# A change to a kernel

A Trainium2 kernel in Tile for eight cores. Each change is traced through the code before it is run; then its result is given, and at the end why.

## The inputs

From the reference program:

~~~python
kernel_name = 'mk_sandwich_d1_jaxref_r8_547120'
~~~

The reference program's inputs, by name, type and shape, before any split over the cores:

~~~text
L0_attn_hidden_states: bfloat16 [1, 1024, 512]
L0_attn_in_proj_w: bfloat16 [18560, 512]
L0_attn_conv_w: bfloat16 [10240, 1, 4]
L0_attn_conv_b: bfloat16 [10240]
L0_attn_dt_bias: bfloat16 [128]
L0_attn_A_log: bfloat16 [128]
L0_attn_D: bfloat16 [128]
L0_attn_norm_w: bfloat16 [8192]
L0_attn_out_proj_w: bfloat16 [512, 8192]
L0_ffn_w_gate: bfloat16 [1376, 512]
L0_ffn_w_up: bfloat16 [1376, 512]
L0_ffn_w_down: bfloat16 [512, 1376]
~~~

## The kernel

This version passes the check below.

~~~python
import numpy as np
import ml_dtypes
import concourse.tile as tile
import concourse.bass as bass
from concourse import mybir
BF = mybir.dt.bfloat16
F32 = mybir.dt.float32
I32 = mybir.dt.int32
AF = mybir.ActivationFunctionType
OP = mybir.AluOpType
ALL = [list(range(8))]
PSUM = bass.MemoryType.PSUM
EIGHT = ("core_a", "core_b", "hbm")
NC = 8
H = 16
EPS = 1e-5
MAGIC = 12582912.0
NI = 11
NDIAG = (2, 1)
EARLY = [0, 1, 2, 3]
POOLD = (1, 2, 3)
CT_ = 0.5 - 2.0 ** -17
def input_shard_spec():
    return {
        "L0_attn_dt_bias": (EIGHT,),
        "L0_attn_A_log": (EIGHT,),
        "L0_attn_D": (EIGHT,),
        "L0_attn_norm_w": (EIGHT,),
        "L0_attn_out_proj_w": (None, EIGHT),
        "L0_ffn_w_gate": (EIGHT, None),
        "L0_ffn_w_up": (EIGHT, None),
        "L0_ffn_w_down": (EIGHT, None),
    }
def _consts():
    ident = np.eye(128, dtype=np.float32)
    sel = np.zeros((128, 240), np.float32)
    for p in range(128):
        sel[p, 112 + p % 16] = 1.0
    mov = np.zeros((128, 4, 128), np.float32)
    vb = np.zeros((128, 4, 32), np.float32)
    for j in range(4):
        for s in range(3):
            vb[:, j, 12 + s] = 1.0
            for h in range(4):
                mov[32 * j + 4 * s + h, h, :] = 1.0
    pen_s = np.zeros((4, 32, 128), np.float32)
    pen_m = np.zeros((4, 32, 4, 128), np.float32)
    for b in range(32):
        for i in range(4):
            pen_s[:, b, 4 * b + i] = 2.0 ** (36 * i)
            if i < 3:
                pen_m[:, b, :, 4 * b + i] = -(2.0 ** (14 - 36 * (i + 1)))
        pen_m[:, b, :, 0:4 * b] = -(2.0 ** 17)
    cat = np.concatenate([ident, sel, pen_m.reshape(128, 512), vb.reshape(128, 128), pen_s.reshape(128, 128),
                          mov.reshape(128, 512)], axis=1)
    tri = np.triu(np.ones((128, 128), np.float32))
    return cat.astype(ml_dtypes.bfloat16), np.concatenate([tri, np.ones((128, 128), np.float32)], axis=1)
def kernel(tc, ins, outs):
    nc = tc.nc
    v, sc, gp, pe, sy = nc.vector, nc.scalar, nc.gpsimd, nc.tensor, nc.sync
    x_d = ins["L0_attn_hidden_states"]
    w_d = ins["L0_attn_in_proj_w"]
    cw_d = ins["L0_attn_conv_w"]
    cb_d = ins["L0_attn_conv_b"]
    out_d = outs[0]
    cbf, cf32 = _consts()
    cbf_d = nc.inline_tensor(cbf, name="cst_bf")
    cf_d = nc.inline_tensor(cf32, name="cst_f32")
    from contextlib import ExitStack
    with ExitStack() as es:
        P1 = es.enter_context(tc.tile_pool(name="one", bufs=1))
        PW = es.enter_context(tc.tile_pool(name="work", bufs=2))
        PX = es.enter_context(tc.tile_pool(name="px", bufs=5))
        PLm = es.enter_context(tc.tile_pool(name="plm", bufs=8))
        PM = es.enter_context(tc.tile_pool(name="pm", bufs=8, space=PSUM))
        ph1 = ExitStack()
        PB = ph1.enter_context(tc.tile_pool(name="ph1", bufs=1))
        PC = ph1.enter_context(tc.tile_pool(name="cacc", bufs=8))
        def mt():
            return PM.tile([128, 512], F32, name="m", tag="m")
        def tt():
            return mt()[:].bitcast(BF)
        pid = sy.partition_id()
        ET = mybir.EngineType
        ms = ExitStack()
        ms.enter_context(tc.manual_schedule())
        xo = PW.tile([128, 512], BF, name="xo", tag="z")
        sy.dma_start(out=xo[:], in_=x_d[0, :, :].rearrange("(h t) d -> h t d", h=2)[:, bass.ds(pid * 64, 64), :])
        cst = P1.tile([128, 1136], BF, name="cst")
        sc.dma_start(out=cst[:, 0:128], in_=cbf_d[:, 0:128])
        ident = cst[:, 0:128]
        sel = cst[:, 128:368]
        pen_m = cst[:, 368:880]
        vbc = cst[:, 880:1008]
        pen_s = cst[:, 1008:1136]
        sm = P1.tile([128, 3, 16], BF, name="sm")
        for i, n in enumerate(("dt_bias", "A_log", "D")):
            sc.dma_start(out=sm[:, i, :], in_=ins["L0_attn_" + n][:].unsqueeze(0).to_broadcast([128, 16]))
        sc.preload_act_table_set("natural_log_exp_and_others")
        sc.dma_start(out=cst[:, 128:1136], in_=cbf_d[:, 128:1136])
        apid = sc.partition_id()
        cwb = PB.tile([128, 10, 4], BF, name="cwb")
        cbb = PB.tile([128, 10], BF, name="cbb")
        for (j0, n, r0) in ((8, 1, apid * 128 + 8192), (9, 1, apid * 128 + 9216), (0, 8, apid * 1024)):
            sc.dma_start(out=cwb[:, j0:j0 + n, :], in_=cw_d[bass.ds(r0, 128 * n), :, :].rearrange("(t p) o k -> p t (o k)", p=128))
            sc.dma_start(out=cbb[:, j0:j0 + n], in_=cb_d[bass.ds(r0, 128 * n)].rearrange("(t p) -> p t", p=128))
        cf = P1.tile([128, 256], F32, name="cf")
        tri, ones = cf[:, 0:128], cf[:, 128:256]
        natw = P1.tile([128, 18, 512], BF, name="natw", tag="WgT")
        slot = [0]
        def load_w(row0, n):
            t = natw[:, slot[0]:slot[0] + 2, :]
            slot[0] += 2
            sy.dma_start(out=t[:, 0:n, :], in_=w_d[bass.ds(row0, 128 * n), :].rearrange("(t p) d -> p t d", p=128))
            return t
        nat = {}
        nat["bc"] = natw[:, 16:18, :]
        sy.dma_start(out=nat["bc"][:, 0, :], in_=w_d[bass.ds(pid * 128 + 16384, 128), :])
        sy.dma_start(out=nat["bc"][:, 1, :], in_=w_d[bass.ds(pid * 128 + 17408, 128), :])
        ndt = PW.tile([16, 512], BF, name="ndt", tag="xw")
        sy.dma_start(out=ndt[:], in_=w_d[bass.ds(pid * 16 + 18432, 16), :])
        nat["x0"] = load_w(pid * 1024 + 8192, 2)
        nat["x1"] = load_w(pid * 1024 + 8192 + 256, 2)
        nwb = PB.tile([128, 8], BF, name="nwb")
        def stats(src, n, nm):
            st = PW.tile([128, v.BN_STATS_DIM], F32, name="st" + nm, tag="st")
            mv = PW.tile([128, v.BN_AGGR_DIM], F32, name="mv" + nm, tag="mv")
            v.bn_stats(st[0:n, :], src)
            v.bn_aggr(mv[0:n, :], st[0:n, :])
            return mv
        mhalf = P1.tile([128, 1], F32, name="mhalf")
        v.memset(mhalf[:], -0.5)
        oneb = P1.tile([128, 1], BF, name="oneb")
        v.memset(oneb[:], 1.0)
        def rstd(out, var):
            v.tensor_scalar(out, var, EPS, None, OP.add)
            return gp.tensor_tensor(out, out, mhalf[0:out.shape[0], :], OP.pow)
        junk = mt()
        for _ in range(31):
            pe.matmul(junk[:, 0:128], ident, ident, start=True, stop=True)
        mv = stats(xo[:], 128, "a")
        rs = PW.tile([128, 1], F32, name="rs", tag="rs")
        first_pow = rstd(rs[:], mv[:, 1:2])
        ho = PW.tile([128, 512], BF, name="ho", tag="z")
        first_ho = v.tensor_scalar(ho[:], xo[:], mv[:, 0:1], rs[:], OP.subtract, OP.mult)
        pt = tt()
        for k in range(4):
            pe.transpose(pt[:, 128 * k:128 * k + 128], ho[:, 128 * k:128 * k + 128], ident)
        hTms = [PW.tile([128, 256], BF, name="hTm%d" % h, tag="xw") for h in range(2)]
        hTm = hTms[1]
        for h in range(2):
            first_hTm = v.tensor_copy(hTms[h][:].rearrange("p (k t) -> p k t", k=4),
                                      pt[:, 0:512].rearrange("p (k t) -> p k t", k=4)[:, :, 64 * h:64 * h + 64])
        hTs = [PB.tile([128, 8, 256], BF, name="hT%d" % h) for h in range(2)]
        with tc.collective(replica_groups=ALL, shared_outs=[t[:] for t in hTs], sems=2) as cc:
            incs_ = [cc.remote_dma_broadcast_einops(hTs[h][:], hTms[h][:], remote_sem=cc.sems[h],
                                                    repeat="R p f -> S p R f") for h in range(2)]
            for h in range(2):
                cc.wait_inc(cc.sems[h], incs_[h], acquire=[hTs[h][:]])
        hTv = [t[:].rearrange("p r (k t) -> p r k t", k=4) for t in hTs]
        gate_d = nc.dram_tensor("gate_d", [1, 1], BF)
        sy.dma_start(out=gate_d[:, :], in_=hTm[0:1, 0:1])
        nat["x2"] = load_w(pid * 1024 + 8192 + 512, 2)
        sy.dma_start(out=cf[:], in_=cf_d[:, :])
        nat["x3"] = load_w(pid * 1024 + 8192 + 768, 2)
        for i in range(4):
            nat["g%d" % i] = load_w(pid * 1024 + 256 * i, 2)
        sy.dma_start(out=nwb[:], in_=ins["L0_attn_norm_w"][:].rearrange("(t p) -> p t", p=128))
        cw = P1.tile([128, 10, 4], F32, name="cw")
        cb = P1.tile([128, 10], F32, name="cb")
        nw = P1.tile([128, 8], F32, name="nw")
        smf = P1.tile([128, 3, 16], F32, name="smf")
        DI = P1.tile([128, 16, 128], BF, name="DI")
        vbig = PB.tile([128, 8, 128], BF, name="vbig", tag="dg")
        Dl = P1.tile([128, 16], BF, name="Dl")
        sc.copy(smf[:], sm[:])
        gp.tensor_copy(vbig[:], vbc.unsqueeze(1).to_broadcast([128, 8, 128]))
        WT = PB.tile([128, 18, 4, 128], BF, name="WT")
        def wtrans(src, j, n, eng):
            p = tt()
            for t in range(n):
                for k in range(4):
                    pe.transpose(p[:, (t * 4 + k) * 128:(t * 4 + k + 1) * 128], src[:, t, 128 * k:128 * k + 128], ident)
            dst = WT[:, j:j + n, :, :].rearrange("p a k c -> p (a k c)")
            if eng:
                sc.copy(dst, p[:, 0:n * 512])
            else:
                v.tensor_copy(dst, p[:, 0:n * 512])
        def wx(i, eng):
            wtrans(nat["x%d" % i], 2 * i, 2, eng)
        def wg(i, eng):
            wtrans(nat["g%d" % i], 10 + 2 * i, 2, eng)
        xpre = PB.tile([128, 10, 516], BF, name="xpre")
        halo = PB.tile([128, 10, 3], BF, name="halo")
        v.memset(xpre[:, :, 0:3], 0.0)
        BT = PB.tile([128, 512], BF, name="BT")
        CT = P1.tile([128, 1024], BF, name="CT")
        Btok = P1.tile([128, 8, 128], BF, name="Btok")
        xtok = {}
        Gm = P1.tile([128, 8, 128], BF, name="Gm")
        acc = {}
        def proj(j, hf):
            ps = mt()
            for k in range(4):
                pe.matmul(ps[:], WT[:, j, k, :], hTv[hf][:, :, k, :], start=(k == 0), stop=(k == 3))
            return ps
        def UP(j, hf):
            ps = proj(j, hf)
            sc.copy(xpre[:, j, 3:515], ps[:])
        def UC(j, hf, part=(0, 4)):
            k0 = 0 if j >= 8 else NDIAG[hf]
            if part[0] == 0:
                if j >= 8:
                    acc[j, hf] = BT[:] if j == 8 else CT[:, 512 * hf:512 * hf + 512]
                else:
                    acc[j, hf] = PC.tile([128, 512], BF, name="ca", tag="ca")[:]
            a = acc[j, hf]
            for k in range(max(k0, part[0]), part[1]):
                if k == k0:
                    v.tensor_scalar(a, xpre[:, j, k:k + 512], cw[:, j, k:k + 1], cb[:, j:j + 1], OP.mult, OP.add)
                else:
                    v.scalar_tensor_tensor(a, xpre[:, j, k:k + 512], cw[:, j, k:k + 1], a, OP.mult, OP.add)
        WdtT = PB.tile([128, 4, 16], BF, name="WdtT")
        p = tt()
        for k in range(4):
            pe.transpose(p[:, 16 * k:16 * k + 16], ndt[:, 128 * k:128 * k + 128], ident[0:16, 0:16])
        v.tensor_copy(WdtT[:].rearrange("p k c -> p (k c)"), p[:, 0:64])
        wtrans(nat["bc"], 8, 2, 0)
        wx(0, 0)
        v.tensor_copy(cw[:, 8:10, :], cwb[:, 8:10, :])
        v.tensor_copy(cb[:, 8:10], cbb[:, 8:10])
        Aneg = P1.tile([128, 16], F32, name="Aneg")
        sc.activation(Aneg[:], smf[:, 1, :], AF.Exp)
        v.tensor_scalar(Aneg[:], Aneg[:], -1.0, None, OP.mult)
        wx(1, 1)
        def keep(k, src):
            junk = mt()
            w = src.shape[-1]
            for _ in range(k):
                pe.matmul(junk[:, 0:w], ident, src, start=True, stop=True)
        UP(8, 0)
        pd = mt()
        for c in range(NC):
            for k in range(4):
                for b in range(2):
                    pe.matmul(pd[64 * b:64 * b + 64, 16 * c:16 * c + 16], hTv[c // 4][:, 2 * (c % 4) + b, k, :],
                              WdtT[:, k, :], start=(k == 0), stop=(k == 3))
        def small(nm):
            return (P1 if nm in ("dec", "wdt") else PB).tile([128, 128], F32, name=nm)
        def c8(t):
            return t[:].rearrange("p (c h) -> p c h", c=8)
        dtr, dta, dtv, adt = small("dtr"), small("dta"), small("dtv"), small("adt")
        acs, tot, dec, wdt, vv = (small(n) for n in ("acs", "tot", "dec", "wdt", "vv"))
        UC(8, 0, (0, 1))
        v.tensor_tensor(c8(dtr), pd[:, 0:128].rearrange("p (c h) -> p c h", c=8),
                        smf[:, 0, :].unsqueeze(1).to_broadcast([128, 8, 16]), OP.add)
        v.tensor_copy(Dl[:], smf[:, 2, :])
        UC(8, 0, (1, 2))
        sc.activation(dta[:], dtr[:], AF.Abs)
        sc.activation(dta[:], dta[:], AF.Exp, scale=-1.0)
        sc.activation(dta[:], dta[:], AF.Ln, bias=1.0)
        v.scalar_tensor_tensor(dtv[:], dtr[:], 0.0, dta[:], OP.max, OP.add)
        v.tensor_tensor(c8(adt), c8(dtv), Aneg[:].unsqueeze(1).to_broadcast([128, 8, 16]), OP.mult)
        v.tensor_scalar(vv[:], dtv[:], 1e-30, None, OP.max)
        UC(8, 0, (2, 3))
        UP(9, 0)
        UP(0, 0)
        sc.copy(cw[:, 0:8, :], cwb[:, 0:8, :])
        sc.copy(cb[:, 0:8], cbb[:, 0:8])
        wx(2, 1)
        pa = mt()
        pe.matmul(pa[:, 0:128], tri, adt[:], start=True, stop=True)
        pe.matmul(pa[:, 128:256], ones, adt[:], start=True, stop=True)
        sc.activation(vv[:], vv[:], AF.Ln)
        stat = PB.tile([128, 8, 128], BF, name="stat")
        acs3 = PB.tile([128, 3, 128], BF, name="acs3")
        mov = P1.tile([128, 8, 512], BF, name="mov", tag="gate1")
        for j in range(4):
            sy.dma_start(out=mov[32 * j:32 * j + 12, :, :],
                         in_=cbf_d[32 * j:32 * j + 12, 1136:1648].unsqueeze(1).to_broadcast([12, 8, 512]))
        n1, n2 = [], []
        def FWL():
            for nm in ("L0_ffn_w_gate", "L0_ffn_w_up"):
                t = PW.tile([128, 2, 512], BF, name="n1", tag="cu")
                sy.dma_start(out=t[:, 0, :], in_=ins[nm][0:128, :])
                sy.dma_start(out=t[0:44, 1, :], in_=ins[nm][128:172, :])
                n1.append(t)
            t = PW.tile([64, 1376], BF, name="n2", tag="state")
            sy.dma_start(out=t[:], in_=ins["L0_ffn_w_down"][:, :])
            n2.append(t)
        def split(src, put, eng, nm, hook=None):
            cur = src
            for s in range(3):
                put(s, cur)
                if hook:
                    hook(s)
                if s < 2:
                    nb = PW.tile([128, 128], BF, name="nb", tag="nb") if nm == "a" else Btok[:, 7, :]
                    nr = PW.tile([128, 128], F32, name="nr", tag="nr") if nm == "a" else (dtr, dta)[s]
                    eng.tensor_copy(nb[:], cur[:])
                    eng.tensor_tensor(nr[:], cur[:], nb[:], OP.subtract)
                    cur = nr
        def put_v(s, cur):
            gp.tensor_copy(vbig[:].rearrange("p c (j r) -> p c j r", j=4)[:, :, :, 4 * s:4 * s + 4],
                          cur[:].rearrange("p (c j h) -> p c j h", c=8, j=4))
        def put_a(s, cur):
            v.tensor_copy(acs3[:, s, :].rearrange("p (j c h) -> p c j h", c=8, j=4),
                          cur[:].rearrange("p (c j h) -> p c j h", c=8, j=4))
        def fill(i):
            if i < 2:
                UP(i + 1, 0)
        v.tensor_copy(acs[:], pa[:, 0:128])
        gp.tensor_tensor(vv[:], vv[:], acs[:], OP.subtract)
        split(acs, put_a, v, "a", fill)
        UC(8, 0, (3, 4))
        p = tt()
        for i in range(3):
            pe.transpose(p[:, 128 * i:128 * i + 128], acs3[:, i, :], ident)
        aT = PB.tile([128, 3, 128], BF, name="aT")
        v.tensor_copy(aT[:].rearrange("p s l -> p (s l)"), p[:, 0:384])
        aD = nc.dram_tensor("aD", [128, 3, 128], BF)
        sy.dma_start(out=aD[:, :, :], in_=aT[:])
        for j in range(4):
            sy.dma_start(out=mov[32 * j + 12:32 * j + 15, :, :].rearrange("s c (h l) -> s (c h) l", h=4),
                         in_=aD[32 * j:32 * j + 32, :, :].rearrange("a s l -> s a l"))
        FWL()
        UC(9, 0, (0, 1))
        split(vv, put_v, gp, "v")
        v.tensor_copy(tot[:], pa[:, 128:256])
        v.tensor_tensor(wdt[:], tot[:], acs[:], OP.subtract)
        ub = PB.tile([128, 128], BF, name="ub")
        sc.activation(ub[:], acs[:], AF.Exp)
        sc.activation(dec[:], tot[:], AF.Exp)
        sc.activation(wdt[:], wdt[:], AF.Exp)
        UP(3, 0)
        wx(3, 1)
        UC(9, 0, (1, 2))
        p = tt()
        for c in range(NC):
            pe.transpose(p[:, 128 * c:128 * c + 128], vbig[:, c, :], ident)
        v.tensor_copy(stat[:].rearrange("p c s -> p (c s)"), p[:])
        p = tt()
        pe.transpose(p[:, 0:128], ub[:], ident)
        uT = PB.tile([128, 128], BF, name="uT")
        v.tensor_copy(uT[:], p[:, 0:128])
        v.tensor_tensor(wdt[:], wdt[:], dtv[:], OP.mult)
        uD = nc.dram_tensor("uD", [128, 128], BF)
        sy.dma_start(out=uD[:, :], in_=uT[:])
        UP(4, 0)
        UC(9, 0, (2, 4))
        UC(0, 0)
        Ls = {}
        lastf = [None, None, None]
        manual = [True]
        def act(out, src, f):
            if lastf[0] != f:
                lastf[0], lastf[2] = f, lastf[1]
            if manual[0] or lastf[2] is None:
                lastf[1] = sc.activation(out, src, f)
            else:
                with tc.issue_after(lastf[2].ins):
                    lastf[1] = sc.activation(out, src, f)
        def exp_table():
            with tc.issue_after(lastf[1].ins):
                sc.preload_act_table_set("natural_log_exp_and_others")
        def decay(c):
            es_ = [mt() for _ in range(4)]
            Ls[c] = PLm.tile([128, 16, 128], BF, name="L", tag="L")
            for j, e in enumerate(es_):
                q = slice(32 * j, 32 * j + 32)
                pe.matmul(e[:], pen_s[q, :], pen_m[q, :], start=True, stop=False, tile_position=(32 * j, 0))
            for j, e in enumerate(es_):
                pe.matmul(e[:], stat[32 * j:32 * j + 15, c, :], mov[32 * j:32 * j + 15, c, :],
                          start=False, stop=True, tile_position=(32 * j, 0))
            for j, e in enumerate(es_):
                act(Ls[c][:, 4 * j:4 * j + 4, :].rearrange("p h l -> p (h l)"), e[:], AF.Exp)
        gp.tensor_tensor(DI[:], ident.unsqueeze(1).to_broadcast([128, 16, 128]),
                         Dl[:].unsqueeze(2).to_broadcast([128, 16, 128]), OP.mult)
        mx = max(NDIAG)
        dg = PB.tile([128, 8, mx, 128], BF, name="dg", tag="dg")
        gp.tensor_tensor(dg[:], ident.unsqueeze(1).unsqueeze(1).to_broadcast([128, 8, mx, 128]),
                         cw[:, 0:8, 0:mx].unsqueeze(3).to_broadcast([128, 8, mx, 128]), OP.mult)
        def silu(out, src):
            return act(out, src, AF.Silu)
        def BCa(hf):
            o = 512 * hf
            silu(BT[:], BT[:])
            silu(CT[:, o:o + 512], CT[:, o:o + 512])
        def BC(hf):
            BCa(hf)
            BCb(hf)
        def BCb(hf):
            o = 512 * hf
            p = tt()
            for c in range(4):
                pe.transpose(p[:, 128 * c:128 * c + 128], BT[:, 128 * c:128 * c + 128], ident)
            v.tensor_copy(Btok[:, 4 * hf:4 * hf + 4, :].rearrange("p c s -> p (c s)"), p[:, 0:512])
            pg = mt()
            for c in range(4):
                q = o + 128 * c
                pe.matmul(pg[:, 128 * c:128 * c + 128], BT[:, 128 * c:128 * c + 128], CT[:, q:q + 128], start=True, stop=True)
            v.tensor_copy(Gm[:, 4 * hf:4 * hf + 4, :].rearrange("p c s -> p (c s)"), pg[:])
        def XT(c):
            hf, o = c // 4, 128 * (c % 4)
            nd = NDIAG[hf]
            xtok[c] = PX.tile([128, 1024], BF, name="xt", tag="xt")
            for g in range(2):
                ps = mt()
                for jj in range(4):
                    j = 4 * g + jj
                    q = slice(128 * jj, 128 * jj + 128)
                    pe.matmul(ps[:, q], acc[j, hf][:, 128 * (c % 4):128 * (c % 4) + 128], ident, start=True, stop=(nd == 0))
                    for k in range(nd):
                        pe.matmul(ps[:, q], xpre[:, j, o + k:o + k + 128], dg[:, j, k, :], start=False, stop=(k == nd - 1))
                silu(xtok[c][:, 512 * g:512 * g + 512], ps[:])
        gates = [None, None]
        def GT(j, hf):
            if gates[hf] is None:
                gates[hf] = P1.tile([128, 8, 512], BF, name="gate%d" % hf, tag="gate%d" % hf)
            ps = proj(10 + j, hf)
            silu(gates[hf][:, j, :], ps[:])
        WoT = P1.tile([128, 8, 512], BF, name="WoT")
        won = []
        wonb = P1.tile([128, 8, 512], BF, name="wonb", tag="gate0")
        def WOL():
            for i in range(4):
                won.append(wonb[:, 2 * i:2 * i + 2, :])
                sy.dma_start(out=won[i].rearrange("p a b -> p (a b)"), in_=ins["L0_attn_out_proj_w"][128 * i:128 * i + 128, :])
        def WO(jj):
            p = tt()
            for a in range(2):
                j = 2 * jj + a
                for i in range(4):
                    pe.transpose(p[:, (4 * a + i) * 128:(4 * a + i + 1) * 128],
                                 won[i].rearrange("p a b -> p (a b)")[:, 128 * j:128 * j + 128], ident)
            for a in range(2):
                j = 2 * jj + a
                v.tensor_scalar(WoT[:, j, :], p[:, 512 * a:512 * a + 512], nw[:, j:j + 1], None, OP.mult)
        recv = [P1.tile([128, 514], BF, name="recv%d" % c) for c in range(NC)]
        cus, states, zs, sqs = {}, {}, {}, {}
        def h64(ap):
            return ap.rearrange("p (h e) -> p h e", e=64)
        def CL(c):
            cus[c] = PW.tile([128, 16, 128], BF, name="cu", tag="cu")
            sy.dma_start(out=cus[c][:].rearrange("p h l -> p (h l)"),
                         in_=uD[16 * c:16 * c + 16, :].rearrange("h l -> (h l)").unsqueeze(0).to_broadcast([128, 2048]))
        def ML(c):
            M = Ls[c]
            v.tensor_tensor(M[:], M[:], Gm[:, c, :].unsqueeze(1).to_broadcast([128, 16, 128]), OP.mult)
        def MD(c):
            gp.tensor_tensor(Ls[c][:], Ls[c][:], DI[:], OP.add)
        def MU(c):
            if c > 0:
                cu = cus[c]
                v.tensor_tensor(cu[:], cu[:], CT[:, 128 * c:128 * c + 128].unsqueeze(1).to_broadcast([128, 16, 128]), OP.mult)
        def MC(c):
            ML(c)
            MU(c)
        xws, sds = {}, {}
        def SA(c):
            xws[c] = PW.tile([128, 1024], BF, name="xw", tag="xw")
            gp.tensor_tensor(h64(xws[c][:]), h64(xtok[c][:]),
                             wdt[:, 16 * c:16 * c + 16].unsqueeze(2).to_broadcast([128, 16, 64]), OP.mult)
        def SD(c):
            sds[c] = P1.tile([128, 1024], BF, name="sd", tag="sd")
            gp.tensor_tensor(h64(sds[c][:]), h64(states[c - 1][:]),
                             dec[:, 16 * c:16 * c + 16].unsqueeze(2).to_broadcast([128, 16, 64]), OP.mult)
        def SB(c):
            new = PW.tile([128, 1024], BF, name="state", tag="state")
            for g in range(2):
                s5 = slice(512 * g, 512 * g + 512)
                pS = mt()
                pe.matmul(pS[:], Btok[:, c, :], xws[c][:, s5], start=True, stop=True)
                if c > 0:
                    v.tensor_tensor(new[:, s5], pS[:], sds[c][:, s5], OP.add)
                else:
                    v.tensor_copy(new[:, s5], pS[:])
            states[c] = new
        def Y(c):
            hf, cq = c // 4, c % 4
            M = Ls[c]
            z = PW.tile([128, 8, 128], BF, name="z", tag="z")
            sq = P1.tile([128, 8, 128], BF, name="sq", tag="sq")
            zs[c], sqs[c] = z, sq
            for g in range(2):
                py = mt()
                for jj in range(4):
                    for b in range(2):
                        h = 8 * g + 2 * jj + b
                        o = py[64 * b:64 * b + 64, 128 * jj:128 * jj + 128]
                        xh = xtok[c][:, 64 * h:64 * h + 64]
                        pe.matmul(o, xh, M[:, h, :], start=True, stop=False)
                        if c not in POOLD:
                            pe.matmul(o, xh, DI[:, h, :], start=False, stop=(c == 0))
                        if c > 0:
                            pe.matmul(o, states[c - 1][:, 64 * h:64 * h + 64], cus[c][:, h, :], start=False, stop=True)
                v.tensor_tensor(z[:, 4 * g:4 * g + 4, :], py[:].rearrange("p (j l) -> p j l", j=4),
                                gates[hf][:, 4 * g:4 * g + 4, 128 * cq:128 * cq + 128], OP.mult)
                sc.activation(sq[:, 4 * g:4 * g + 4, :].rearrange("p j l -> p (j l)"), py[:], AF.Square)
        def OPJ(c):
            z, sq = zs[c], sqs[c]
            ob, os = mt(), mt()
            last = c == NC - 1
            outs_ = ((ob, 0, 288), (mt(), 288, 512)) if last else ((ob, 0, 512),)
            def part(j):
                for o, a, b in outs_:
                    pe.matmul(o[:, a:b], z[:, j, :], WoT[:, j, a:b], start=(j == 0), stop=(j == 7))
            for j in range(7):
                part(j)
            for j in range(8):
                pe.matmul(os[:, 0:1], sq[:, j, :], oneb[:], start=(j == 0), stop=(j == 7))
            part(7)
            snd = PW.tile([128, 514], BF, name="snd", tag="snd")
            if c == NC - 1:
                sc.copy(snd[:, 0:288], ob[:, 0:288])
            else:
                sc.copy(snd[:, 0:512], ob[:])
            v.tensor_scalar(snd[:, 512:513], os[:, 0:1], EPS / 8192.0, None, OP.mult)
            v.scalar_tensor_tensor(snd[:, 513:514], os[:, 0:1], EPS / 8192.0, snd[:, 512:513], OP.mult, OP.subtract)
            if c == NC - 1:
                v.tensor_copy(snd[:, 288:512], outs_[1][0][:, 288:512])
            with tc.collective(replica_groups=ALL, shared_outs=[recv[c][:]], sems=1) as cc:
                inc = cc.remote_dma_broadcast_einops(recv[c][:], snd[:], remote_sem=cc.sems[0],
                                                     rearrange="R (S t) e -> S (R t) e")
                cc.wait_inc(cc.sems[0], inc, acquire=[recv[c][:]])
        WgTp = P1.tile([128, 8 * 1376 + 32], BF, name="WgT", tag="WgT")
        WgT = WgTp[:, 0:8 * 1376].rearrange("p (a r c) -> p a r c", a=8, r=8)
        WdT = P1.tile([128, NI, 8, 64], BF, name="WdT")
        wgs = [P1.tile([128, 4, 172], BF, name="wgs%d" % a, tag=("sd", "sq")[a]) for a in range(2)]
        wds = PW.tile([128, NI, 64], BF, name="wds", tag="z")
        def FW(a):
            p = tt()
            if a < 2:
                for k in range(4):
                    pe.transpose(p[:, 172 * k:172 * k + 128], n1[a][:, 0, 128 * k:128 * k + 128], ident)
                    pe.transpose(p[:, 172 * k + 128:172 * k + 172], n1[a][0:44, 1, 128 * k:128 * k + 128], ident[0:44, 0:44])
                v.tensor_copy(wgs[a][:].rearrange("p k c -> p (k c)"), p[:, 0:688])
            else:
                v.memset(wds[96:128, 10, :], 0.0)
                for i in range(NI):
                    w = 128 if i < 10 else 96
                    src = n2[0][:, 128 * i:128 * i + w]
                    pe.transpose(p[0:w, 64 * i:64 * i + 64], src, ident[0:64, 0:64])
                v.tensor_scalar(wds[:, 0:10, :].rearrange("p i c -> p (i c)"), p[:, 0:640], 128.0, None, OP.mult)
                v.tensor_scalar(wds[0:96, 10, :], p[0:96, 640:704], 128.0, None, OP.mult)
        def FWX():
            with tc.collective(replica_groups=ALL, shared_outs=[WgTp[:, 0:8 * 1376], WdT[:]], sems=3) as cc:
                for i, (o, w) in enumerate(((WgT[:, 0:4, :, :], wgs[0]), (WgT[:, 4:8, :, :], wgs[1]), (WdT[:], wds))):
                    n = cc.remote_dma_broadcast_einops(o, w[:], remote_sem=cc.sems[i], repeat="R p a c -> S p a R c")
                    cc.wait_inc(cc.sems[i], n, acquire=[o])
        def pad():
            v.memset(WgTp[:, 8 * 1376:8 * 1376 + 32], 0.0)
        def halo_out():
            gp.tensor_copy(halo[:], xpre[:, :, 512:515])
            gp.tensor_copy(xpre[:, :, 0:3], halo[:])
        UP(5, 0)
        UP(6, 0)
        decay(0)
        UC(1, 0)
        WOL()
        wg(0, 0)
        UC(2, 0)
        UP(7, 0)
        wg(1, 1)
        UC(3, 0)
        sc.copy(nw[:], nwb[:])
        wg(2, 1)
        UC(4, 0)
        decay(1)
        BCa(0)
        UC(5, 0)
        UC(6, 0)
        UC(7, 0)
        FW(0)
        wg(3, 0)
        FW(1)
        FW(2)
        ms.close()
        ms.enter_context(tc.manual_schedule(engines={ET.Pool, ET.SP}))
        manual[0] = False
        pad()
        CL(1)
        CL(2)
        XT(0)
        BCb(0)
        SA(0)
        FWX()
        MC(0)
        XT(1)
        SA(1)
        WO(0)
        WO(1)
        WO(2)
        WO(3)
        GT(0, 0)
        GT(1, 0)
        SB(0)
        SD(1)
        XT(2)
        SA(2)
        GT(2, 0)
        MC(1)
        XT(3)
        halo_out()
        MD(1)
        UP(8, 1)
        SB(1)
        UP(9, 1)
        GT(3, 0)
        UC(8, 1)
        GT(4, 0)
        GT(5, 0)
        UC(9, 1)
        GT(6, 0)
        GT(7, 0)
        BCa(1)
        exp_table()
        Y(0)
        SD(2)
        SB(2)
        SA(3)
        UP(0, 1)
        BCb(1)
        decay(2)
        OPJ(0)
        UP(1, 1)
        UC(0, 1)
        Y(1)
        CL(3)
        decay(3)
        MC(2)
        MD(2)
        UP(2, 1)
        SD(3)
        SB(3)
        UC(1, 1)
        OPJ(1)
        decay(4)
        UP(3, 1)
        MC(3)
        MD(3)
        UC(2, 1)
        UP(4, 1)
        decay(5)
        Y(2)
        CL(4)
        UP(5, 1)
        UC(3, 1)
        UP(6, 1)
        decay(6)
        OPJ(2)
        UC(4, 1)
        Y(3)
        CL(5)
        SD(4)
        UP(7, 1)
        UC(5, 1)
        decay(7)
        OPJ(3)
        UC(6, 1)
        GT(0, 1)
        GT(1, 1)
        ms.close()
        ms.enter_context(tc.manual_schedule())
        manual[0] = True
        LATE = [c for c in range(NC) if c not in EARLY]
        NE = len(EARLY)
        hold = [PLm.tile([128, 1024], F32, name="hold%d" % i, tag="L") for i in range(4)]
        xr = hold[3][:].bitcast(BF).rearrange("p (a b) -> p a b", a=4)
        PLs = []
        qf = P1.tile([128, 8], F32, name="qf")
        def warm(k):
            junk = mt()
            for _ in range(k):
                pe.matmul(junk[:], ident, WoT[:, 0, :], start=True, stop=True)
        def tail(cs, xres, nm):
            n = 16 * len(cs)
            po = mt()
            pq = mt()
            def reduce(i0, i1):
                for t, w0, w in ((po, 0, 512), (pq, 512, 2)):
                    for i in range(i0, i1):
                        st = sel[:, 112 - 16 * i:112 - 16 * i + n]
                        pe.matmul(t[0:n, 0:w], st, recv[cs[i]][:, w0:w0 + w], start=(i == 0), stop=(i == len(cs) - 1))
            early = nm == "e"
            if early:
                reduce(0, len(cs))
            else:
                reduce(0, len(cs) - 1)
                yield
                reduce(len(cs) - 1, len(cs))
            q = qf[:, 4 * (not early):4 * (not early) + 2]
            sc.activation(q[0:n, :], pq[0:n, 0:2], AF.Copy, bias=EPS * EPS / 2.0)
            yield
            st1 = PW.tile([128, v.BN_STATS_DIM], F32, name="sto" + nm, tag="st")
            mv = PW.tile([128, v.BN_AGGR_DIM], F32, name="mvo" + nm, tag="mv")
            v.bn_stats(st1[0:n, :], po[0:n, :])
            if not early:
                yield
            v.bn_aggr(mv[0:n, :], st1[0:n, :])
            f = qf[:, 4 * (not early) + 2:4 * (not early) + 3]
            v.scalar_tensor_tensor(f[0:n, :], q[0:n, 0:1], q[0:n, 1:2], mv[0:n, 1:2], OP.add, OP.add)
            gp.tensor_tensor(f[0:n, :], f[0:n, :], mhalf[0:n, :], OP.pow)
            x1 = hold[0][:, 0:512] if early else PLs[0].tile([128, 512], F32, name="x1" + nm)[:]
            v.tensor_scalar(x1[0:n, :], po[0:n, :], mv[0:n, 0:1], None, OP.subtract)
            yield
            v.scalar_tensor_tensor(x1[0:n, :], x1[0:n, :], f[0:n, :], xres, OP.mult, OP.add)
            yield
            mv2 = stats(x1[0:n, :], n, "p" + nm)
            r2 = qf[:, 4 * (not early) + 3:4 * (not early) + 4]
            rstd(r2[0:n, :], mv2[0:n, 1:2])
            yield
            h2 = hold[1][:, 0:256].bitcast(BF) if early else PLs[0].tile([128, 512], BF, name="h2" + nm)[:]
            v.tensor_scalar(h2[0:n, :], x1[0:n, :], mv2[0:n, 0:1], r2[0:n, :], OP.subtract, OP.mult)
            yield
            p = tt()
            for k in range(4):
                pe.transpose(p[:, n * k:n * k + n], h2[0:n, 128 * k:128 * k + 128], ident[0:n, 0:n])
            yield
            hT2 = (hold[2][:, 0:2 * n].bitcast(BF) if early else PLs[0].tile([128, 4 * n], BF, name="hT2" + nm)[:])
            v.tensor_copy(hT2, p[:, 0:4 * n])
            hT2 = hT2.rearrange("p (k t) -> p k t", k=4)
            yield
            PL = PLs[0]
            iq = PL.tile([128, NI, n], BF, name="iq" + nm)
            step = 4
            signed = (2,) if early else (1, 2)
            grp = [(i0, min(step, NI - i0)) for i0 in range(0, NI, step)]
            T = {}
            def part_a(g):
                i0, ni = grp[g]
                w = ni * n
                pgt, put = mt(), mt()
                for (ps, a) in ((pgt, 0), (put, 4)):
                    for i in range(ni):
                        for k in range(4):
                            w0 = 1376 * (a + k) + 128 * (i0 + i)
                            pe.matmul(ps[:, n * i:n * i + n], WgTp[:, w0:w0 + 128],
                                      hT2[:, k, :], start=(k == 0), stop=(k == 3))
                sg = PL.tile([128, step * n], F32, name="sg%d" % g + nm)[:, 0:w]
                cl = PL.tile([128, step * n], F32, name="cl%d" % g + nm)[:, 0:w]
                it = cl.bitcast(I32)
                T[g] = (sg, cl, it, put[:, 0:w], iq[:, i0:i0 + ni, :].rearrange("p i t -> p (i t)"))
                sc.activation(sg, pgt[:, 0:w], AF.Silu, scale=1.0 / 128.0)
            def mul(g):
                sg, cl, it, up, _ = T[g]
                v.tensor_tensor(sg, sg, up, OP.mult)
                if g in signed:
                    sc.activation(cl, sg, AF.Sign)
            def clip(g):
                sg, cl, it, up, _ = T[g]
                v.tensor_scalar(cl, sg, -CT_, CT_, OP.max, OP.min)
            def shift(g):
                sg, cl, it, up, _ = T[g]
                if g in signed:
                    v.scalar_tensor_tensor(it, cl, -CT_, sg, OP.mult, OP.add)
                else:
                    v.tensor_tensor(it, sg, cl, OP.subtract)
            def clamp(g):
                sg, cl, it, up, o = T[g]
                v.tensor_scalar(o, it, -128.0, 127.0, OP.max, OP.min)
            def down(i0, i1):
                for i in range(i0, i1):
                    w = WdT[:, i, :, :].rearrange("p r c -> p (r c)")
                    for b in range(4):
                        pe.matmul(pdn[:, n * b:n * b + n], w[:, 128 * b:128 * b + 128], iq[:, i, :],
                                  start=(i == 0 and b == 0), stop=(i == NI - 1 and b == 3))
            if early:
                part_a(0)
                mul(0)
                part_a(1)
                clip(0)
                shift(0)
                mul(1)
                clamp(0)
                clip(1)
                shift(1)
                yield
                part_a(2)
                yield
                clamp(1)
                pdn = mt()
                down(0, 8)
                warm(8)
                yield
                mul(2)
                yield
                shift(2)
                clamp(2)
                down(8, NI)
                yield
            else:
                part_a(0)
                yield
                part_a(1)
                yield
                mul(0)
                clip(0)
                yield
                part_a(2)
                yield
                shift(0)
                clamp(0)
                mul(1)
                yield
                mul(2)
                yield
                shift(1)
                clamp(1)
                shift(2)
                clamp(2)
                yield
                pdn = mt()
                down(0, NI)
                yield
            cl = PL.tile([128, 4 * n], F32, name="cl" + nm)
            it = cl[:].bitcast(I32)
            dT = PL.tile([128, 4, n], BF, name="dT" + nm)
            yo = PL.tile([n, 512], BF, name="yo" + nm)
            r3 = PL.tile([128, 4], F32, name="r3" + nm)
            rr, nmean, ss = (r3[0:n, i:i + 1] for i in range(3))
            dn = PL.tile([128, 512], F32, name="dn" + nm)
            def back():
                pT = tt()
                for b in range(4):
                    pe.transpose(pT[0:n, 128 * b:128 * b + 128], dT[:, b, :], ident)
                return pT[0:n, 0:512]
            dTf = dT[:].rearrange("p b t -> p (b t)")
            if early:
                sc.activation(cl[:], pdn[:, 0:4 * n], AF.Sign)
                yield
                v.scalar_tensor_tensor(it, cl[:], -CT_, pdn[:, 0:4 * n], OP.mult, OP.add)
                yield
                v.tensor_scalar(dTf, it, -128.0, 127.0, OP.max, OP.min)
                yield
                pT = back()
                yield
                sc.activation(dn[0:n, :], pT, AF.Copy, accum_out=ss)
                yield
                v.tensor_scalar(nmean, ss, -1.0 / 512.0, None, OP.mult)
                yield
                sc.activation(dn[0:n, :], pT, AF.Square, bias=nmean, accum_out=ss)
                yield
                v.tensor_scalar(rr, ss, 1.0 / 512.0, EPS, OP.mult, OP.add)
                gp.tensor_tensor(rr, rr, mhalf[0:n, :], OP.pow)
                yield
                sc.activation(dn[0:n, :], pT, AF.Identity, bias=nmean)
                yield
                v.scalar_tensor_tensor(yo[:], dn[0:n, :], rr, x1[0:n, :], OP.mult, OP.add)
            else:
                v.tensor_scalar(cl[:], pdn[:, 0:4 * n], -CT_, CT_, OP.max, OP.min)
                v.tensor_tensor(it, pdn[:, 0:4 * n], cl[:], OP.subtract)
                yield
                v.tensor_scalar(dTf, it, -128.0, 127.0, OP.max, OP.min)
                pT = back()
                mv3 = stats(pT, n, "d" + nm)
                rstd(rr, mv3[0:n, 1:2])
                v.tensor_scalar(dn[0:n, :], pT, mv3[0:n, 0:1], None, OP.subtract)
                yield
                v.scalar_tensor_tensor(yo[:], dn[0:n, :], rr, x1[0:n, :], OP.mult, OP.add)
            yos.append(yo)
            yield
        yos = []
        def finish():
            n = [16 * len(EARLY), 16 * len(LATE)]
            plan = [(0, 0, n[0], EARLY, PL.tile([n[0], 8, 512], BF, name="fine"))]
            finl = PL.tile([n[1], 8, 512], BF, name="finl")
            for i, c in enumerate(LATE):
                plan.append((1, 16 * i, 16 * i + 16, [c], finl[16 * i:16 * i + 16]))
            with tc.collective(replica_groups=ALL, shared_outs=[p[-1][:] for p in plan], sems=len(plan)) as cc:
                incs = []
                for i, (w, r0, r1, _, t) in enumerate(plan):
                    if i == 1:
                        run(L_, 3)
                    incs.append(cc.remote_dma_broadcast_einops(t[:], yos[w][r0:r1, :], remote_sem=cc.sems[i],
                                                               repeat="R p f -> S p R f"))
                for i, (_, _, _, _, t) in enumerate(plan):
                    cc.wait_inc(cc.sems[i], incs[i], acquire=[t[:]])
            for p_, (_, _, _, cs, t) in enumerate(plan):
                for i, c in enumerate(cs):
                    (sy, sc)[p_ % 2].dma_start(
                        out=out_d[0, 128 * c:128 * c + 128, :].rearrange("(r t) d -> t r d", r=8),
                        in_=t[16 * i:16 * i + 16, :, :])
        def run(g, k):
            for _ in range(k):
                if next(g, 0) == 0:
                    return False
            return True
        for c in range(NC):
            i, r = (0, 16 * c) if c < NE else (1, 16 * (c - NE))
            sy.dma_start(out=xr[r:r + 16, i, :], in_=x_d[0, bass.ds(pid * 16 + 128 * c, 16), :])
        E_ = tail(EARLY, xr[0:16 * NE, 0, :], "e")
        L_ = tail(LATE, xr[0:128 - 16 * NE, 1, :], "l")
        UC(7, 1)
        XT(4)
        SA(4)
        ML(4)
        MU(4)
        ML(5)
        GT(2, 1)
        XT(5)
        SA(5)
        ML(6)
        GT(3, 1)
        GT(4, 1)
        SB(4)
        SD(5)
        MU(5)
        run(E_, 1)
        GT(5, 1)
        run(E_, 1)
        XT(6)
        SA(6)
        run(E_, 1)
        GT(6, 1)
        run(E_, 1)
        ML(7)
        GT(7, 1)
        Y(4)
        CL(6)
        SB(5)
        SD(6)
        XT(7)
        ph1.close()
        PLs.append(es.enter_context(tc.tile_pool(name="tail", bufs=1, reuse_waits="tile")))
        PL = PLs[0]
        Y(5)
        CL(7)
        MU(6)
        SB(6)
        OPJ(4)
        MU(7)
        Y(6)
        run(E_, 1)
        OPJ(5)
        run(E_, 1)
        Y(7)
        run(E_, 1)
        OPJ(6)
        OPJ(7)
        run(E_, 1)
        run(L_, 1)
        run(L_, 1)
        run(E_, 1)
        run(L_, 1)
        run(E_, 1)
        run(L_, 1)
        run(E_, 1)
        run(L_, 1)
        run(L_, 1)
        run(E_, 1)
        run(L_, 1)
        run(L_, 1)
        run(E_, 1)
        run(L_, 1)
        run(E_, 1)
        run(E_, 1)
        run(L_, 1)
        run(E_, 1)
        run(E_, 1)
        run(L_, 1)
        run(L_, 1)
        run(E_, 1)
        run(E_, 1)
        run(L_, 1)
        run(L_, 1)
        run(E_, 1)
        run(L_, 1)
        run(L_, 1)
        run(E_, 1)
        run(L_, 1)
        run(E_, 1)
        finish()
        ms.close()
~~~

## The check

Each version is built for the chip and then run in the instruction-level simulator with its race detector on. The run must end, and the outputs must be finite and agree with the reference within bounds. A version can fail by a data race, a semaphore race, a deadlock, NaN or inf, wrong values, a read of memory that it has not written, or a refusal by the build. The simulator fills memory that was never written with NaN and refuses most reads of bytes that still belong to an earlier tile. Tile gives a tile its slot at its first write; tiles of one tag take their slots in the order in which the code first writes them, while other ready work may be reordered; a deadlock over slots is found when the kernel is built.

## Change 1, to the kernel above

~~~diff
--- before.py
+++ after.py
@@ -466,7 +466,10 @@
             gp.tensor_tensor(h64(sds[c][:]), h64(states[c - 1][:]),
                              dec[:, 16 * c:16 * c + 16].unsqueeze(2).to_broadcast([128, 16, 64]), OP.mult)
         def SB(c):
-            new = PW.tile([128, 1024], BF, name="state", tag="state")
+            if c % 3 == 2:
+                new = P1.tile([128, 1024], BF, name="statex", tag="statex")
+            else:
+                new = PW.tile([128, 1024], BF, name="state", tag="state")
             for g in range(2):
                 s5 = slice(512 * g, 512 * g + 512)
                 pS = mt()
~~~

### Trace

1. There is one hunk, in `SB(c)`. For `c % 3 == 2` the state tile becomes `P1.tile([128, 1024], BF, name="statex", tag="statex")`, a new one-slot tag in pool "one". Every other c keeps `PW` tag "state" with two slots. The shape stays 128 by 1024 bf16, 2048 bytes per partition. No semaphore, PSUM bank or index changes.

2. Which calls move? `SB` runs for c = 0 to 6, so c = 2 and c = 5 take "statex". Both halves of `new` are written by `v.tensor_tensor(new[:, s5], pS[:], sds[c][:, s5], OP.add)` for g = 0, 1, which covers columns 0 to 1023. Then `states[c] = new`, so `SD(c+1)` and `Y(c+1)` read the same object. No byte is read before it is written. The operands are PSUM plus SBUF into SBUF on VectorE, with one PSUM input, and the add for `SD` on GpSimd sees only SBUF.

3. Can slot reuse lock up? First writers of "state" are n2 (slot 0), SB(0) (slot 1), SB(1) (slot 0, after `FW(2)` reads n2), SB(3) (slot 1), SB(4) (slot 0), SB(6) (slot 1). SB(3) needs the readers of states[0], namely SD(1) and Y(1); both are written earlier, Y(1) before `CL(3)`. SB(4) needs SD(2) and Y(2), also earlier. SB(6) needs SD(4) and Y(4); Y(4) stands before SB(5). For "statex", SB(5) needs SD(3) and Y(3), both before the last manual section. Every release precedes its claimant, so no cycle arises.

4. Does the single slot lose data? states[2] is last read by Y(3), states[5] by SD(6) and Y(6). There is no third statex tile. Tile orders the reuse through tile dependencies, so neither a race nor a stale value follows.

5. Does the extra tag fit? Pool "one" is open to the end, beside "work", "px", "plm", "ph1" and "cacc". Bytes per partition in "one", padded to 32: cst 2272, sm 96, cf 1024, WgT max(18432, 22080) = 22080, mhalf and oneb 64, cw 160, cb 64, nw 32, smf 192, DI 4096, Dl 32. That is 30112. CT, Btok and Gm add 6144, Aneg 64, dec and wdt 1024, giving 37344. gate1 (with mov) 8192, gate0 (with wonb) 8192, WoT 8192 give 61920. Eight recv at 1056 add 8448, sd and sq 4096, WdT 11264, qf 32. The sum before the change is 85760; with statex it is 87808.

6. "work", two slots each: z 2048, xw 2048, st, mv and rs 96 (taking each statistics tile as at most 32 bytes), cu 4096, state 2752 (set by n2's 1376 columns), nb 256, nr 512, snd 1056. That is 12864, doubled 25728. The old state slots do not shrink. "px" is 5 × 2048 = 10240; "plm" is 8 × 4096 = 32768; "cacc" is 8 × 1024 = 8192.

7. "ph1": cwb 96, cbb 32, nwb 32, two hT 8192, dg 4096, WT 18432, xpre 10336, halo 64, BT 1024, WdtT 128, seven small tiles 3584, stat 2048, acs3 768, aT 768, ub 256, uT 256. The sum is 50112.

8. Totals while "ph1" and "cacc" are open: before, 85760 + 25728 + 10240 + 32768 + 50112 + 8192 = 212800. After, 214848. The Trainium skill's SBUF page gives 224 KiB active less 16 KiB of descriptor scratch, about 208 KiB usable, or 212992 bytes. The old total sits 192 bytes below that; the new one is 1856 bytes above it.

9. Can statex take space that "ph1" gives back? `ph1.close()` comes late, after `SB(5)`, while the first statex tile is written at `SB(2)`, when xpre, WT and the `ca` tiles are still in use. "one" is also opened before "ph1", so statex coexists with it. The overrun does not close.

10. Weighed: data flow, slot order and operands hold. The overflow of 1856 bytes is met first, at allocation, on any schedule. The remaining doubt is the exact usable limit, which the page calls approximate. The forecast is a build refusal for lack of SBUF space.

Verdict before the run: the build refuses it (chance of passing: 12 in 100).

### Result

The version was refused by the build.

~~~text
ValueError: Not enough space for pool "cacc" with 8 kb per partition, max_allocated=0 in MemoryType.SB. There was 6.03125 kb per partition left
Pool allocated at kernel.py:86
~~~

## Trying a fix

Step 8 found it: the 2048 bytes of "statex" leave pool "cacc" 6.03125 kb of its 8 kb, short by 2016 bytes, not 1856. The tile needs a slot already paid for; tag "xt" has five of 2048 bytes, and pool "px" stays open until the end.

~~~diff
--- before.py
+++ after.py
@@ -468,5 +468,5 @@
         def SB(c):
             if c % 3 == 2:
-                new = P1.tile([128, 1024], BF, name="statex", tag="statex")
+                new = PX.tile([128, 1024], BF, name="statex", tag="xt")
             else:
                 new = PW.tile([128, 1024], BF, name="state", tag="state")
~~~

All pool sizes return to those of the passing kernel. In tag "xt", XT(0) to XT(3) and SB(2) fill five fresh slots. XT(4), XT(5), XT(6), SB(5) and XT(7) then reuse them in turn, and every old reader ends by Y(3), written before XT(4). No claimant waits on a later reader. The remaining risk is a changed schedule in the middle section that exposes an unforeseen slot or ordering conflict, which looks small. Chance of passing: 93 in 100.

The patched version passed the check.

The run confirms that the space fits again and that the check finds no race or deadlock with the state of c = 2 and c = 5 in tag "xt"; the patched version was not run on a chip. The patch cures the fault for the check. It gives up the separate slot of "statex": five "xt" slots now serve ten tiles, so `XT(4)` reuses a slot that an earlier tile held.

## Why change 1 failed

Pools that are open together must fit one partition; the build enforces this at the pool where the space runs out, here "cacc", which need not be the pool that grew. Before the change these lines were protected because every state tile went through the two "state" slots that `n2` had already sized, so the states added no bytes of their own. That left a margin of 32 bytes.

On a chip. The build refuses this version, so no program exists and nothing reaches a chip.

The trace in hindsight. The forecast was right, for the right cause. Steps 5 to 9 decided it: the byte sum, and the finding that "ph1" space is still held.

Step 8 is false in its margins: "192 bytes below that; the new one is 1856 bytes above it". The sums of steps 5 to 7 recount correctly, and the remaining 160 bytes come from something the printed lines do not show: the exact limit that step 10 rightly called approximate. Step 10 repeats the wrong 1856. Step 2 also calls the GpSimd operation of `SD` an add; the code multiplies there with `OP.mult`, which does not touch the verdict.

The slot order of tag "state" in step 3 was run in the patched version, which keeps it, and held. The reuse of a single "statex" slot in steps 3 and 4 agrees with the code but was never run.

To carry over. When a change gives a tile a new tag, add its padded bytes, times the slots of that tag, to the bytes of all pools open at the same time and compare with the usable SBUF; a margin of a few dozen bytes cannot take a 2048-byte slot.
